# A change to a kernel

A Trainium2 kernel in raw Bass. Each change is traced through the code before it is run; then its result is given, and at the end why.

## The inputs

The reference program's inputs, by name, type and shape:

~~~text
x: float32 [12500, 256]
src: int32 [200000]
dst: int32 [200000]
edge_weight: float32 [200000]
L0_gnn_W: float32 [2, 4, 256, 32]
L0_gnn_b: float32 [2, 4, 32]
L0_gnn_att: float32 [1, 4, 64]
L0_gnn_scale: float32 [2, 4, 32]
L0_gnn_offset: float32 [2, 4, 32]
L1_gnn_W_msg: float32 [512, 256]
L1_gnn_b_msg: float32 [256]
L1_gnn_W_upd: float32 [512, 256]
L1_gnn_b_upd: float32 [256]
L1_gnn_gamma: float32 [256]
L1_gnn_beta: float32 [256]
~~~

## The kernel

This version passes the check below. Parts that the changes do not touch are left out, as marked.

~~~python
import concourse.bass as bass
from concourse import mybir
from contextlib import ExitStack
f32 = mybir.dt.float32
i32 = mybir.dt.int32
bf16 = mybir.dt.bfloat16
ALU = mybir.AluOpType
ACT = mybir.ActivationFunctionType
AX = mybir.AxisListType
N = 12500
E = 200000
NT = 98
NP = 49
# ... lines 14 to 16 left out
CROWS = 1664
NS = 1664
NGT = NS // 4
NG = 407
NC = 13
NB = 100
LANES = 125
COLS = 16
CAP = 48
PW = 5 * CAP + 2
# ... lines 27 to 49 stand in the diff
U_EDGE = {"u0": 12, "u1": 12}
U_ROOT = 2 + 16
# ... lines 52 to 55 left out
FIRSTS = [(2, c0, min(c0 + 4, NC)) for c0 in range(0, NC, 4)]
TABS = [(kind, c0, min(c0 + 4, NC)) for kind in range(2) for c0 in range(0, NC, 4)]
# ... lines 58 to 120 left out
def gnn(nc, x, xT, src, dst, srcB, dstB, ewB, dst0, W0, b0, att, scale, offset, Wm, bm, Wu, bu, gam, bet, cst, out):
    ctx = ExitStack()
    with ctx:
        def sb(name, shape, dt=f32):
            return ctx.enter_context(nc.sbuf_tensor(name, shape, dt))
        sems = {}
        def S(name):
            name = SHARED[name][0] if name in SHARED else name
            if name not in sems:
                sems[name] = ctx.enter_context(nc.semaphore("q_" + name))
            return sems[name]
        def base(name):
            return SHARED[name][1] if name in SHARED else 0
        def waitn(e, name, v):
            if not isinstance(v, int) or v > 0:
                e.wait_ge(S(name), v + base(name))
        def dram(name, shape, dt=f32):
            return nc.dram_tensor(name, shape, dt).ap()
        srcT = dram("d_src", (CROWS, 128), i32)
        dstT = dram("d_dst", (CROWS, 128), i32)
# ... lines 141 to 143 left out
        rows_l = d_l.rearrange("(a b) -> a b", b=256)
# ... lines 145 to 152 left out
        d_loc = dram("d_loc", (NS, 128))
        srcF, dstF = (t.rearrange("a b -> (a b)").rearrange("(a b c) -> a b c", b=128, c=1) for t in (srcT, dstT))
        big = sb("big", [128, NT + 1, 256])
# ... lines 156 to 165 left out
        zer = sb("zer", [128, 256])
        flg = sb("flg", [128, 1], i32)
        ident = c[:, C_ID:C_ID + 128]
        iota = c[:, C_IO:C_IO + 128]
        ltri = c[:, C_LT:C_LT + 128]
        ones = sb("ones", [128, 128])
        onesb = sb("onesb", [3, 128], bf16)
        b3 = sb("b3", [3, 3, 256], bf16)
# ... lines 174 to 177 left out
        A = sb("arena", [128, AW])
        small = sb("small", [128, 4, 112])
        wm = sb("wm", [128, 2, 512])
        wut = sb("wut", [128, 2, 256])
        bbt = sb("bbt", [128, 256])
        def carve(buf, start=0):
            at = [start]
            def take(*shape):
                n = 1
                for s in shape:
                    n *= s
                v = buf[:, at[0]:at[0] + n]
                at[0] += n
                assert at[0] <= buf.shape[1], at[0]
                if len(shape) == 1:
                    return v
                names = "abcd"[:len(shape)]
                return v.rearrange(f"p ({' '.join(names)}) -> p {' '.join(names)}",
                                   **{k: s for k, s in zip(names, shape)})
            return take
        PS = [ctx.enter_context(nc.psum_tensor(f"ps{i}", [128, 512], f32)) for i in range(8)]
        s_const, s_w, s_pad, s_tab, s_dl = (S(n) for n in ("const", "w", "pad", "tab", "dl"))
        s_A = S("A")
        s_Ap, s_At, s_tl = (S(n) for n in ("Ap", "At", "tl"))
# ... lines 202 to 208 left out
        def b16(v):
            return v.bitcast(bf16)
# ... lines 211 to 226 stand in the diff
        flat = big[:, :, :].rearrange("p a b -> p (a b)")
        take = carve(flat, 8000 + 3456 + 2 * NC * 128)
        tfp = grid(b16(take(1600)), 2)
        payp = b16(take(8000)).rearrange("p (c a t) -> p c a t", a=5, t=2)
# ... lines 231 to 235 left out
        take = carve(flat)
        OHS = [b16(take((NT * COLS + 32) // 2)) for _ in range(4)]
        LB = [b16(take(NT // 2)) for _ in range(2)]
        PR = [grid(b16(take(NT * COLS // 2)), NT) for _ in range(2)]
        EQ = [grid(b16(take(120)), COLS - 1) for _ in range(2)]
        RK = grid(b16(take(COLS)), 2)
# ... lines 242 to 247 stand in the diff
            return v.rearrange("p c (n t) -> p c n t", t=2)
        take = carve(A)
        padi = take(128).bitcast(i32)
        cnt = take(100)
        before = take(100)
        diag = take(100)
        thr, first, rows, part, lower, flag, wide = (take(1) for _ in range(7))
        ri = take(1).bitcast(i32)
        st, fi, la, nf, bA, bB, dC = (take(100) for _ in range(7))
        st_i, fi_i, la_i, le_i = (take(100).bitcast(i32) for _ in range(4))
        tS, cS, tfl = (take(NC) for _ in range(3))
        cI, tI = (take(NC).bitcast(i32) for _ in range(2))
        dbi = take(100).bitcast(i32)
        dbase = take(100)
        lim, tl, cm, ncnt, nrow, ovA, ovE, ovF, over = (take(1) for _ in range(9))
        offi = [take(1).bitcast(i32) for _ in range(4)]
        nci = take(1).bitcast(i32)
        nri = take(1).bitcast(i32)
        dg, nsr, fsl = (take(100) for _ in range(3))
        tSe, cSe, tfe = (take(NC) for _ in range(3))
# ... lines 268 to 274 stand in the diff
        TS = [take(2, 256) for _ in range(4)]
        UN = take(2, 128)
        srB = take(1600).bitcast(i32)
        dsB = take(1600).bitcast(i32)
        wB = take(1600)
        take = carve(A, 7680)
        gR = take(NC, 256)
        take = carve(A, 7680)
        edge = take(NC, 128)
        past = b16(take(NC * 64))
        take = carve(A, 11008)
# ... lines 286 to 288 left out
        take = carve(A)
# ... lines 290 to 307 left out
        take = carve(A)
# ... lines 309 to 311 left out
        take = carve(tabE[:, :, :, :].rearrange("p a b c -> p (a b c)"))
# ... lines 313 to 324 left out
        take = carve(big[:, :, :].rearrange("p a b -> p (a b)"))
# ... lines 326 to 355 left out
        block = ctx.enter_context(nc.Block())
# ... lines 357 to 359 left out
        def stored_p(e):
            e.wait_ge(S("b_s3"), 16 * NP)
        def stored_b(e):
            stored_own(e)
            stored_p(e)
            e.wait_ge(S("b_s1"), 16 * NP)
            e.wait_ge(S("b_s4"), 16 * NP)
# ... lines 367 to 369 left out
        def unsorted(e, name, body):
            r = e.alloc_register(name)
            e.load([r], flg[0:1, 0:1])
            with e.If_ne(r, 0):
# ... lines 374 to 414 stand in the diff
                    e.dma_start(buf[g % 4][:, :, 0:128 + LASTR],
                                xT.rearrange("(k p) n -> p k n", p=128)[:, :, j * 256:N]).then_inc(S(f"{p}_xt{g % 4}"), 16)
                else:
                    e.dma_start(buf[g % 4], xT.rearrange("(k p) n -> p k n", p=128)[:, :, bass.ds(j * 256, 256)])\
# ... lines 419 to 431 stand in the diff
                if q >= 0:
                    waitn(e, "a_gm", q + 1)
                    e.dma_start(pair(d_t, q), TS[q % 4]).then_inc(S(f"a_ts{q % 4}"), 16)
            drive(e, NP + 3, 4, load, tail=5)
            e.wait_ge(S("tb"), T_TILE)
            e.wait_ge(s_tl, 32)
            e.dma_start(d_tile.rearrange("c p -> p c"), tIe, allow_slow_non_contiguous=True).then_inc(s_tl, 16)
# ... lines 439 to 506 left out
        def _(e):
            e.memset(zer[:, :], 0.0).then_inc(s_pad, 1)
            e.memset(padi, -1).then_inc(s_pad, 1)
            e.memset(ones[:, :], 1.0).then_inc(s_pad, 1)
            e.wait_ge(s_A, A_ROW)
            e.indirect_dma_start(out=row_i[0:NT + 1, :], out_offset=None, in_=dst.rearrange("(p c) -> p c", p=125),
                                 in_offset=bass.IndirectOffsetOnAxis(ap=ri[0:NT + 1, :], axis=0)).then_inc(S("Ar"), 16)
            e.wait_ge(s_tab, 16 * 8)
            e.wait_ge(s_A, A_CHUNK)
            for k, (t, d) in enumerate(((dstF, gD.bitcast(i32)), (srcF, gS.bitcast(i32)))):
# ... lines 517 to 524 stand in the diff
                if not done(j, NB, 3):
                    waitn(e, "s_of", j - 2)
# ... lines 527 to 531 left out
            e.wait_ge(S("s_sc"), 16 * NB)
# ... lines 533 to 535 left out
            for cc in range(NC):
                e.indirect_dma_start(out=gR[:, cc, :], out_offset=None, in_=rows_l,
                                     in_offset=bass.IndirectOffsetOnAxis(ap=cIe[:, cc:cc + 1], axis=0)).then_inc(S(f"tg{cc // 4}"), 16)
# ... lines 539 to 548 left out
            waitn(e, "d_x", NP)
# ... lines 550 to 556 left out
            def slow():
                e.dma_start(uS[0:LANES, :], srcB).then_inc(S("u_l"), 16)
                e.dma_start(uD[0:LANES, :], dstB).then_inc(S("u_l"), 16)
# ... lines 560 to 598 left out
                e.dma_start(WU, Wu.rearrange("(k p) n -> p k n", p=128)).then_inc(S("u_w"), 16)
                e.dma_start(BB, bet.rearrange("(a n) -> a n", a=1).to_broadcast([128, 256])).then_inc(S("u_w"), 16)
# ... lines 601 to 612 left out
                looped(e, NT, final, tail=1)
                e.wait_ge(S("u_o"), 16 * NT)
# ... lines 615 to 624 stand in the diff
                    e.activation(tabS[:, c0 * 32:c1 * 32, :], v, ACT.Copy).then_inc(s_At, 1)
                else:
                    e.activation(tabK[:, c0 * 32:c1 * 32, :], v, ACT.Copy).then_inc(s_At, 1)
            def sort(j, g, i, a):
                h = g % 2
                if not done(j, NB):
                    waitn(e, "s_L", j + 1)
                    waitn(e, "s_pr", j - 1)
                    e.activation(LB[h][0:LANES, :], PS[h][0:LANES, 0:NT], ACT.Copy).then_inc(S("s_lb"), 1)
                    waitn(e, "s_F", j - 1)
                    e.activation(EQ[h][0:LANES], grid(PS[h][0:LANES, 256:496], COLS - 1), ACT.Square).then_inc(S("s_e2"), 1)
                    waitn(e, "s_e2", j + 1)
                    e.activation(EQ[h][0:LANES], EQ[h][0:LANES], ACT.Relu, scale=-1.0, bias=1.0).then_inc(S("s_eq"), 1)
                q = j - 2
                if 0 <= q < NP:
                    waitn(e, "a_re", q + 1)
                    waitn(e, "a_lk", q + 1)
                    for b in range(2):
                        for d in range(4):
                            v = e.activation(TS[q % 4][:, b, 128 + 32 * d:160 + 32 * d], TS[q % 4][:, b, 32 * d:32 * d + 32], ACT.Copy,
                                             scale=sm(q, 16 + 4 * b + d, 1))
                    v.then_inc(S("a_gm"), 1)
                if a:
                    waitn(e, f"a_ts{g}", 16 * uses(i, g, 4, 4))
                    waitn(e, "a_mm", j + 1)
                    e.activation(TS[g % 4][:, :, 0:128], q2(PS[6 + h][:, 0:256]), ACT.Relu).then_inc(S("a_re"), 1)
                if not done(j, NB, 2):
                    waitn(e, "s_run", q)
                    waitn(e, "s_of", q)
                    e.activation(over[0:NT, :], ends[0:NT, q:q + 1], ACT.Relu, scale=-1.0, bias=lim[0:NT, :]).then_inc(S("s_ov"), 1)
                    waitn(e, "s_ov", q + 1)
                    waitn(e, "s_sc", 16 * (q - 3))
                    e.activation(offi[q % 4][0:NT, :], over[0:NT, :], ACT.Identity, scale=-1.0, bias=lim[0:NT, :]).then_inc(S("s_of"), 1)
                    rec = REC[q % 4][0:NT].rearrange("p (r k) -> p r k", k=2)
                    waitn(e, "s_O", q + 1)
# ... lines 660 to 670 stand in the diff
                v = PS[n % 2][:, 0:(c1 - c0) * 128]
                if kind == 0:
                    e.activation(tabD[:, c0 * 32:c1 * 32, :], v.rearrange("p (a b) -> p a b", b=4), ACT.Copy).then_inc(S("ta"), 1)
                else:
                    e.activation(tabE[:, c0 * 32:c1 * 32, 1, :], v.rearrange("p (a b) -> p a b", b=4), ACT.Copy).then_inc(S("ta"), 1)
            e.wait_ge(S("tb"), T_DONE)
            e.activation(iotaP, iota, ACT.Copy).then_inc(S("e_io"), 1)
# ... lines 678 to 684 left out
            def own(j, o):
                if o == 1:
                    waitn(e, "d_mm", j + 1)
                    e.activation(FS(j), FS(j), ACT.Relu).then_inc(S("d_re"), 1)
# ... lines 689 to 695 left out
            def node(p, o):
# ... lines 697 to 706 left out
                if o == 12:
# ... lines 708 to 710 left out
                    for b in range(2):
                        e.activation(XN[:, b, :], X1[p % 2][:, b, :], ACT.Identity,
                                     bias=sb2(p, 104 + b, 1), scale=sb2(p, 102 + b, 1)).then_inc(S("b_nm"), 1)
# ... lines 714 to 744 left out
            def node1(p, o):
                u = UH[p % 3]
                if o == 1:
                    waitn(e, "g_mm", p)
                    waitn(e, "g_tr", p + 1)
                    for b in range(2):
                        a = e.activation(AT[:, 2 * b:2 * b + 2, :], q4(PG[:, :])[:, 2 * b:2 * b + 2, :], ACT.Copy,
                                         scale=has[:, 2 * p + b:2 * p + b + 1])
                    a.then_inc(S("g_at"), 1)
                if o == 4:
                    waitn(e, "g_h", p + 1)
                    e.activation(u, u, ACT.Relu).then_inc(S("g_re"), 1)
# ... lines 757 to 759 left out
                if o == 9:
                    waitn(e, "g_a1", 2 * (p + 1))
                    waitn(e, "g_rn", p + 1)
                    for b in range(2):
                        e.activation(u[:, b, :], u[:, b, :], ACT.Identity,
                                     bias=sm(p, 104 + b, 1), scale=sm(p, 102 + b, 1)).then_inc(S("g_n1"), 1)
# ... lines 766 to 768 left out
                if o == 16:
                    waitn(e, "g_rm", p + 1)
                    for b in range(2):
                        e.activation(u[:, b, :], u[:, b, :], ACT.Identity,
                                     bias=sm(p, 54 + b, 1), scale=sm(p, 52 + b, 1)).then_inc(S("g_n2"), 1)
            for g in range(F_END):
# ... lines 775 to 778 left out
                if g < NG:
                    waitn(e, "f_m", 2 * (g + 1))
                    e.activation(G1[g % 8], G1[g % 8], ACT.Relu).then_inc(S("f_re"), 1)
        @block.tensor
        def _(e):
            e.wait_ge(s_pad, 3)
            e.wait_ge(s_A, A_M)
# ... lines 786 to 802 stand in the diff
            def half(o, t, b, c0, n):
                for k in range(2):
# ... lines 805 to 811 stand in the diff
                    waitn(e, "s_lb", j - 1)
                    t = tfp[0:LANES, j * COLS:j * COLS + COLS, 0]
                    b15 = [LANES, COLS, COLS - 1]
# ... lines 815 to 835 left out
                if a:
                    waitn(e, "a_re", j - 1)
# ... lines 838 to 841 left out
                if not done(j, NB, 2):
                    waitn(e, "s_rec", j - 3)
                    waitn(e, "s_pay", j - 1)
                    for k in range(COLS):
                        for f, n, o in ((0, 2 + 2 * CAP, 0), (2 + 2 * CAP, 2 * CAP, 2), (2 + 4 * CAP, CAP, 2 + CAP)):
# ... lines 847 to 853 stand in the diff
            for cc in range(NC):
                m = e.matmul(PS[6][:, 2 + 2 * cc:4 + 2 * cc], past[0:NT - 1, cc * 128:(cc + 1) * 128], bet2[0:NT - 1, :], start=True, stop=True)
            m.then_inc(S("tp"), 1)
            for n, (kind, c0, c1) in enumerate(TABE):
                if kind == 0:
                    e.wait_ge(S(f"tg{c0 // 4}"), 16 * (c1 - c0))
                wait(e, S("ta"), n - 1)
                for cc in range(c0, c1):
                    m = e.transpose(PS[n % 2][:, (cc - c0) * 128:(cc - c0 + 1) * 128],
# ... lines 863 to 869 stand in the diff
                if o == 0:
                    waitn(e, "d_x", j - 1)
# ... lines 872 to 913 left out
            waitn(e, "b_pq", 3 * NP)
# ... lines 915 to 937 left out
            def node1(p, o):
                if o == 0:
                    waitn(e, "g_h", p)
                    waitn(e, "f_acc", min(LAST_ROW[p], 4 * NG))
                    for b in range(2):
                        for k in range(2):
                            m = e.transpose(PG[:, (2 * b + k) * 128:(2 * b + k + 1) * 128], big[:, 2 * p + b, k * 128:(k + 1) * 128], ident)
                    m.then_inc(S("g_tr"), 1)
# ... lines 946 to 952 stand in the diff
                    m.then_inc(S("g_mm"), 1)
            for g in range(F_END):
# ... lines 955 to 957 left out
            def slow():
# ... lines 959 to 969 left out
                def middle(j, g, i):
# ... lines 971 to 977 left out
                    bias(PS[3][:, 0:256], 1).then_inc(S("ump"), 1)
# ... lines 979 to 981 left out
                def final(j, g, i):
# ... lines 983 to 991 left out
                    bias(PS[5][:, 0:256], 2).then_inc(S("ufp"), 1)
# ... lines 993 to 995 left out
        def _(e):
            n = [0]
            def A1(ins):
# ... lines 999 to 1020 stand in the diff
            P1(e.tensor_copy(iotaB, iota))
            b15 = [128, COLS, COLS - 1]
            P1(e.tensor_tensor(msk, iota[:, 0:COLS - 1].unsqueeze(1).to_broadcast(b15),
                               iota[:, 0:COLS].unsqueeze(2).to_broadcast(b15), ALU.is_ge))
            P1(e.tensor_scalar(msk, msk, 1000.0, None, ALU.mult))
# ... lines 1026 to 1063 stand in the diff
                               accum_out=part[0:NT + 1, :]))
            A1(e.scalar_tensor_tensor(lower[0:NT + 1, :], rows[0:NT + 1, :], 1600.0, part[0:NT + 1, :], ALU.mult, ALU.add))
# ... lines 1066 to 1073 stand in the diff
            A1(e.tensor_scalar(bB[:, 0:NT], dC[:, 0:NT], 127.0, None, ALU.add))
            A1(e.tensor_copy(la_i[:, 0:NT], bB[:, 0:NT]))
            A1(e.tensor_scalar(le_i[:, 0:NT], la_i[:, 0:NT], 7, None, ALU.arith_shift_right))
# ... lines 1077 to 1104 left out
            A1(e.tensor_scalar(fsl[:, 0:NT], c[:, C_IO:C_IO + NT], -16.5, -27.5, ALU.mult, ALU.add))
            A1(e.tensor_tensor(fsl[:, 0:NT], fsl[:, 0:NT], a[:, 0:NT], ALU.add))
            A1(e.tensor_tensor(fsl[:, 0:NT], fsl[:, 0:NT], la[:, 0:NT], ALU.add))
# ... lines 1108 to 1120 stand in the diff
                P1(e.memset(OHS[g][:, NT * COLS:], 0.0))
            assert m[0] == S_PREP
            def sort(j, g, i, a):
# ... lines 1124 to 1129 stand in the diff
                    with nc.allow_low_precision("counts below 256"):
                        e.tensor_reduce(RK[L], grid(PS[2 + h][L, 0:7 * COLS], 7).unsqueeze(2).to_broadcast([LANES, COLS, 2, 7]),
                                        AX.X, ALU.add)\
                         .then_inc(S("s_rk"), 1)
                if not done(j, NB):
                    waitn(e, "s_O", j - 3)
                    b49 = [LANES, COLS, NT // 2, 2]
                    e.tensor_tensor(twos(ohs(OHS[g][L])), iotaB[L, 0:NT].rearrange("p (n t) -> p n t", t=2).unsqueeze(1).to_broadcast(b49),
                                    tfp[L, bass.ds(j * COLS, COLS), :].unsqueeze(2).to_broadcast(b49), ALU.is_equal).then_inc(S("s_oh"), 1)
                if 0 <= q < NP:
                    waitn(e, "a_ar", q)
                    waitn(e, "a_re", q + 1)
# ... lines 1142 to 1149 left out
                if not done(j, NB, 1):
                    waitn(e, "s_F", j - 2)
                    waitn(e, "s_lb", j)
                    e.tensor_tensor(PR[1 - h][L], ohs(OHS[(g - 1) % 4][L]),
                                    LB[1 - h][L, :].unsqueeze(1).to_broadcast([LANES, COLS, NT]), ALU.mult).then_inc(S("s_pr"), 1)
                if 0 <= q < NP:
                    waitn(e, "a_u", q + 1)
                    e.tensor_reduce(bh(sm(q, 0, 8)), h4(UN), AX.X, ALU.add).then_inc(S("a_ar"), 1)
                if not done(j, NB, 2):
# ... lines 1159 to 1161 left out
                    e.tensor_tensor(PAY[h][L, :, 2:PW].rearrange("p c (a n t) -> p c a n t", a=5, t=2),
                                    twos(OHR[L]).unsqueeze(2).to_broadcast(b5),
                                    payp[L, bass.ds((j - 2) * COLS, COLS)].unsqueeze(3).to_broadcast(b5), ALU.mult).then_inc(S("s_pay"), 1)
# ... lines 1165 to 1170 left out
            def T1(ins):
                m[0] += 1
                ins.then_inc(S("tb"), 1)
                e.wait_ge(S("tb"), m[0])
            B = slice(0, NT)
            e.wait_ge(S("s_run"), NB)
# ... lines 1177 to 1185 left out
            e.wait_ge(S("tp"), 1)
# ... lines 1187 to 1189 left out
            e.wait_ge(S("tp"), 2)
# ... lines 1191 to 1197 left out
            T1(e.tensor_reduce(cm[B], made[B], AX.X, ALU.max))
            T1(e.tensor_tensor(ovA[B], run[B], lim[B], ALU.is_gt))
            T1(e.scalar_tensor_tensor(ovs[B, 1:2], cm[B], float(CAP), ovA[B], ALU.is_gt, ALU.add))
# ... lines 1201 to 1211 stand in the diff
                w = sli[:, 0:(c1 - c0) * 128].rearrange("p (a b) -> p a b", b=4)
                T1(e.tensor_scalar(w, v, 14, None, ALU.arith_shift_right))
                T1(e.tensor_scalar(v, v, 16383, None, ALU.bitwise_and))
# ... lines 1215 to 1222 stand in the diff
            e.wait_ge(S("e_io"), 1)
            regs = [e.alloc_register(f"dvt{k}") for k in range(4)]
            def edge0(j, g, i):
# ... lines 1226 to 1230 left out
                if not done(j, NG):
                    e.tensor_tensor(OH[g % 2], iotaP.unsqueeze(1).to_broadcast(b4),
                                    tabE[:, j, 0, :].unsqueeze(2).to_broadcast(b4), ALU.is_equal).then_inc(S("e_oh"), 1)
# ... lines 1234 to 1239 left out
            def own(j, o):
                if o == 2:
# ... lines 1242 to 1244 left out
                    e.tensor_reduce(bh(so(j, 32, 8)), h4(FS(j)), AX.X, ALU.add).then_inc(S("d_hs"), 1)
                    waitn(e, "d_u", j + 1)
                    e.tensor_reduce(bh(so(j, 0, 8)), h4(US), AX.X, ALU.add).then_inc(S("d_ar"), 1)
# ... lines 1248 to 1373 left out
            def node1(p, o):
# ... lines 1375 to 1391 left out
                if o in (8, 15):
# ... lines 1393 to 1395 left out
                    waitn(e, names[1], p + 1)
                    e.scalar_tensor_tensor(sm(p, rn, 2), sm(p, at, 4).rearrange("p (b t) -> p b t", t=2)[:, :, 0], -1.0,
# ... lines 1398 to 1404 stand in the diff
                    e.wait_ge(S("g_x"), 16 * (p + 1))
                    waitn(e, "g_gm", p + 1)
# ... lines 1407 to 1422 left out
            def slow():
# ... lines 1424 to 1440 left out
                def norm(U, buf, to, n, eps):
# ... lines 1442 to 1445 left out
                    def wide(v):
# ... lines 1447 to 1537 left out
def constants():
# ... lines 1539 to 1542 left out
    c[:, C_IO:C_IO + 128] = p[None, :]
    c[:, C_LT:C_LT + 128] = p[None, :] < p[:, None]
# ... lines 1545 to 1550 stand in the diff
    import concourse.bacc as _bacc
    from concourse import mybir as _mybir
# ... lines 1553 to 1570 left out
~~~

## The check

Each version is built for the chip and then run in the instruction-level simulator with its race detector on. The run must end, and the outputs must be finite and agree with the reference within bounds. A version can fail by a data race, a semaphore race, a deadlock, NaN or inf, wrong values, a read of memory that it has not written, or a refusal by the build. The simulator fills memory that was never written with NaN and refuses most reads of bytes that still belong to an earlier tile.

## Change 1, to the kernel above

~~~diff
--- before.py
+++ after.py
@@ -27,23 +27,24 @@
 LROWS = 19
 LC = LROWS * 128
 ZROW = NT * LROWS
-C_ID, C_IO, C_LT, C_PID, C_STEP, C_DUMP = 0, 128, 256, 384, 385, 398
-CW = 399
+C_ID, C_IO, C_LT, C_PID, C_STEP, C_DUMP, C_BIG = 0, 128, 256, 384, 385, 398, 399
+CW = 400
 AW = 12032
 A_M = 3
 A_ROW = A_M + 2
-A_BIAS = A_ROW + 3 + 2 + 15 + 1
-A_CNT = A_BIAS + 4
+A_CNT = A_ROW + 2 + 5 + 4
 A_FLAG = A_CNT + 2
 A_TILE = A_FLAG + 8 + 14 + 2 + 4 + 1
 A_CHUNK = A_TILE + 4
-A_LOC = A_CHUNK + 10
-S_PREP = 9 + 13 + 6 + 2
+A_BIAS = A_CHUNK + 9 + 2 * 5 + 1
+A_LOC = A_BIAS + 1
+P_TILE, P_NODE, P_W1, P_DST, P_W2 = 10, 11, 12, 14, 16
+S_PREP = P_W2 + 2 + 6
 T_ENDS = 5
 T_STEP = T_ENDS + 4
 T_CHUNK = T_STEP + 2
 T_TILE = T_CHUNK + 1
-T_FLAG = T_TILE + 7
+T_FLAG = T_TILE + 7 + 5
 T_FIRST = T_FLAG + 4
 T_DONE = T_FIRST + 12 + 1
 U_KEYS = {"u0": 4, "u1": 3}
@@ -211,16 +212,16 @@
         def grid(v, n):
             return v.rearrange("p (a b) -> p a b", b=n)
         take = carve(big[:, :, :].rearrange("p a b -> p (a b)"))
-        dst_i = take(1600).bitcast(i32)
-        nxt_i = take(1600).bitcast(i32)
-        row_i = take(1600).bitcast(i32)
-        junk = take(1600)
-        junk2 = take(1600)
         brow = take(3, 256)
         bpart = take(3, 256)
         brem = take(3, 256)
         bsum = take(3, 256)
         bbf = take(3, 128).bitcast(bf16)
+        row_i = take(1600).bitcast(i32)
+        junk = take(1600)
+        junk2 = take(1600)
+        tileA = take(1600).bitcast(i32)
+        dst_i = take(1600).bitcast(i32)
         gS = take(NC, 128)
         gD = take(NC, 128)
         g13, h13 = (v[:, 0:NC * NT].rearrange("p (a b) -> p a b", a=NC) for v in (junk, junk2))
@@ -242,6 +243,9 @@
         OHR = grid(b16(take(CAP * COLS // 2)), CAP)
         PAY = [grid(b16(take(COLS * PW // 2)), PW) for _ in range(2)]
         REC = [take(2 * CAP) for _ in range(4)]
+        take(9856 - 9762)
+        take(1600)
+        vt = take(1600)
         def ohs(v):
             return v[:, 0:NT * COLS].rearrange("p (c n) -> p c n", n=NT)
         def twos(v):
@@ -268,7 +272,8 @@
         cIe, tIe = (take(NC).bitcast(i32) for _ in range(2))
         ends = take(NB + 1)
         made = take(NB)
-        acol, dcol, ovs = take(1), take(2), take(2)
+        acol, nxt_i, ovs = take(1), take(1).bitcast(i32), take(2)
+        take(1)
         top = 128 + 100 * 19 + 8 + 9 + 6 + NC * 10 + 2 * NB + 6
         take = carve(A, top)
         XT0 = [take(2, 256) for _ in range(4)]
@@ -374,41 +379,31 @@
                 body()
         @block.sync
         def _(e):
+            e.dma_start(c[:, :], cst).then_inc(s_const, 16)
             e.dma_start(dst_i[0:125, :], dst.rearrange("(p c) -> p c", p=125)).then_inc(s_dl, 16)
-            e.dma_start(nxt_i[0:124, :], dst[1:1 + 124 * 1600].rearrange("(p c) -> p c", p=124)).then_inc(s_dl, 16)
-            e.dma_start(nxt_i[124:125, 0:1599], dst[1 + 124 * 1600:E].rearrange("(a c) -> a c", a=1)).then_inc(s_dl, 16)
-            e.dma_start(nxt_i[124:125, 1599:1600], dst[E - 1:E].rearrange("(a c) -> a c", a=1)).then_inc(s_dl, 16)
-            e.dma_start(c[:, :], cst).then_inc(s_const, 16)
             e.dma_start(srB[0:LANES, :], srcB).then_inc(S("s_in"), 16)
-            e.dma_start(dsB[0:LANES, :], dstB).then_inc(S("s_in"), 16)
-            e.dma_start(wB[0:LANES, :], ewB).then_inc(S("s_in"), 16)
-            e.dma_start(dbi, dst0.rearrange("(a b) -> a b", a=1).to_broadcast([128, 100])).then_inc(S("s_in"), 16)
-            for t, s in ((srcT, src), (dstT, dst)):
+            for n, b in enumerate((b0.rearrange("(a o) h d -> a (o h d)", a=1), bm.rearrange("(a n) -> a n", a=1),
+                                   bu.rearrange("(a n) -> a n", a=1))):
+                e.dma_start(brow[0:3, n, :], b.to_broadcast([3, 256])).then_inc(S("s_br"), 16)
+            e.dma_start(wB[0:LANES, :], ewB).then_inc(S("s_inw"), 16)
+            for t, s in ((dstT, dst), (srcT, src)):
                 e.dma_start(t[0:1562, :], s[0:1562 * 128].rearrange("(a b) -> a b", b=128)).then_inc(s_tab, 16)
                 e.dma_start(t[1562:1563, 0:64], s[1562 * 128:E].rearrange("(a b) -> a b", a=1)).then_inc(s_tab, 16)
             e.wait_ge(s_pad, 3)
-            for t, q in ((srcT, zer[:, 0:128].bitcast(i32)), (dstT, padi)):
+            for t, q in ((dstT, padi), (srcT, zer[:, 0:128].bitcast(i32))):
                 e.dma_start(t[1562:1563, 64:128], q[0:1, 0:64]).then_inc(s_tab, 16)
                 e.dma_start(t[1563:1664, :], q[0:101, :]).then_inc(s_tab, 16)
-            e.dma_start(rows_l[0:14 * 128, :].rearrange("(b p) c -> p b c", p=128),
-                        zer[:, :].unsqueeze(1).to_broadcast([128, 14, 256])).then_inc(S("s_lz"), 16)
-            e.dma_start(rows_l[14 * 128:ZROW + 1, :], zer[0:ZROW + 1 - 14 * 128, :]).then_inc(S("s_lz"), 16)
-            for n, b in enumerate((b0.rearrange("(a o) h d -> a (o h d)", a=1), bm.rearrange("(a n) -> a n", a=1),
-                                   bu.rearrange("(a n) -> a n", a=1))):
-                e.dma_start(brow[0:3, n, :], b.to_broadcast([3, 256])).then_inc(s_w, 16)
+            e.dma_start(dsB[0:LANES, :], dstB).then_inc(S("s_ind"), 16)
+            e.dma_start(dbi, dst0.rearrange("(a b) -> a b", a=1).to_broadcast([128, 100])).then_inc(S("s_ind"), 16)
             for k in range(2):
                 for o in range(2):
                     e.dma_start(w0[:, k, o * 128:(o + 1) * 128].rearrange("p (h d) -> p h d", h=4),
                                 W0[o, :, k * 128:(k + 1) * 128, :].rearrange("h p d -> p h d")).then_inc(s_w, 16)
-            e.dma_start(wm[:, :, 0:256], Wm[0:256, :].rearrange("(k p) n -> p k n", p=128)).then_inc(s_w, 16)
-            e.dma_start(wm[:, :, 256:512], Wm[256:512, :].rearrange("(k p) n -> p k n", p=128)).then_inc(s_w, 16)
             for o in range(2):
                 e.dma_start(attb[:, o * 128:(o + 1) * 128].rearrange("p (h d) -> p h d", h=4),
                             att[0:1, :, o * 32:(o + 1) * 32].to_broadcast([128, 4, 32])).then_inc(s_w, 16)
             e.dma_start(scb[:, :], scale.rearrange("(a o) h d -> a (o h d)", a=1).to_broadcast([128, 256])).then_inc(s_w, 16)
             e.dma_start(ofb[:, :], offset.rearrange("(a o) h d -> a (o h d)", a=1).to_broadcast([128, 256])).then_inc(s_w, 16)
-            e.dma_start(wut[:, :, :], Wu[0:256, :].rearrange("(k p) n -> p k n", p=128)).then_inc(S("w2"), 16)
-            e.dma_start(bbt[:, :], bet.rearrange("(a n) -> a n", a=1).to_broadcast([128, 256])).then_inc(S("w2"), 16)
             def loadt(p, buf, j, g):
                 waitn(e, p + "_mm", j - 3)
                 if known(j, lambda j: j == NP - 1):
@@ -419,13 +414,24 @@
                      .then_inc(S(f"{p}_xt{g % 4}"), 16)
             loadt("a", XT0, 0, 0)
             loadt("a", XT0, 1, 1)
+            e.dma_start(rows_l[0:14 * 128, :].rearrange("(b p) c -> p b c", p=128),
+                        zer[:, :].unsqueeze(1).to_broadcast([128, 14, 256])).then_inc(S("s_lz"), 16)
+            e.dma_start(rows_l[14 * 128:ZROW + 1, :], zer[0:ZROW + 1 - 14 * 128, :]).then_inc(S("s_lz"), 16)
             e.wait_ge(s_A, A_TILE)
             e.dma_start(d_tile.rearrange("c p -> p c"), tI, allow_slow_non_contiguous=True).then_inc(s_tl, 16)
             e.wait_ge(s_tl, 16)
             e.dma_start(trow[:, :], d_tile).then_inc(s_tl, 16)
-            e.wait_ge(s_A, A_LOC)
-            e.dma_start(d_loc.rearrange("(c p) n -> p c n", p=128), gD).then_inc(S("lc"), 16)
+            e.dma_start(wm[:, :, 0:256], Wm[0:256, :].rearrange("(k p) n -> p k n", p=128)).then_inc(s_w, 16)
+            e.dma_start(wm[:, :, 256:512], Wm[256:512, :].rearrange("(k p) n -> p k n", p=128)).then_inc(s_w, 16)
+            e.dma_start(wut[:, :, :], Wu[0:256, :].rearrange("(k p) n -> p k n", p=128)).then_inc(S("w2"), 16)
+            e.dma_start(bbt[:, :], bet.rearrange("(a n) -> a n", a=1).to_broadcast([128, 256])).then_inc(S("w2"), 16)
+            e.dma_start(nxt_i[0:124, :], dst[1600:E].rearrange("(p c) -> p c", c=1600)[:, 0:1],
+                        allow_slow_non_contiguous=True).then_inc(s_dl, 16)
+            e.dma_start(nxt_i[124:125, :], dst[E - 1:E].rearrange("(a c) -> a c", a=1)).then_inc(s_dl, 16)
             def load(j, g, i):
+                if j == 8:
+                    e.wait_ge(s_A, A_LOC)
+                    e.dma_start(d_loc.rearrange("(c p) n -> p c n", p=128), gD).then_inc(S("lc"), 16)
                 if j + 2 < NP:
                     loadt("a", XT0, j + 2, g + 2)
                 q = j - 3
@@ -517,8 +523,6 @@
                 for cc in range(NC):
                     e.indirect_dma_start(out=d[:, cc, :], out_offset=None, in_=t,
                                          in_offset=bass.IndirectOffsetOnAxis(ap=cI[:, cc:cc + 1], axis=1)).then_inc(S(f"Ag{k}"), 16)
-            e.wait_ge(s_w, 16 * 13)
-            e.wait_ge(S("s_prep"), S_PREP)
             e.wait_ge(S("s_lz"), 32)
             def sort(j, g, i, a):
                 h = g % 2
@@ -615,10 +619,24 @@
             unsorted(e, "pool_u", slow)
         @block.scalar
         def _(e):
-            e.wait_ge(s_pad, 3)
-            for n, (kind, c0, c1) in enumerate(TABS + FIRSTS):
+            def doubled(v):
+                return v.unsqueeze(2).to_broadcast([LANES, NB * COLS, 2])
+            e.wait_ge(S("s_inw"), 16)
+            e.activation(payp[0:LANES, :, 1], doubled(wB[0:LANES]), ACT.Copy).then_inc(S("s_pc"), 1)
+            e.wait_ge(S("s_prep"), P_TILE)
+            e.activation(tfp[0:LANES], doubled(tileA[0:LANES]), ACT.Copy).then_inc(S("s_pc"), 1)
+            e.wait_ge(S("s_prep"), P_NODE)
+            e.activation(payp[0:LANES, :, 0], doubled(srB[0:LANES]), ACT.Relu, scale=16384.0, bias=c[0:LANES, C_BIG:C_BIG + 1]).then_inc(S("s_pc"), 1)
+            e.wait_ge(S("s_prep"), P_W1)
+            e.activation(payp[0:LANES, :, 3], doubled(wB[0:LANES]), ACT.Copy).then_inc(S("s_pc"), 1)
+            e.wait_ge(S("s_prep"), P_DST)
+            e.activation(payp[0:LANES, :, 2], doubled(dsB[0:LANES].bitcast(f32)), ACT.Copy).then_inc(S("s_pc"), 1)
+            e.wait_ge(S("s_prep"), P_W2)
+            e.activation(payp[0:LANES, :, 4], doubled(wB[0:LANES]), ACT.Copy).then_inc(S("s_pc"), 1)
+            def block(n):
+                kind, c0, c1 = (TABS + FIRSTS)[n]
                 e.wait_ge(s_Ap, n + 3)
-                v = PS[n % 2][:, 0:(c1 - c0) * 128].rearrange("p (a b) -> p a b", b=4)
+                v = PS[6 + n % 2][:, 0:(c1 - c0) * 128].rearrange("p (a b) -> p a b", b=4)
                 if kind == 0:
                     e.activation(tabN[:, c0 * 32:c1 * 32, :], v, ACT.Copy, scale=-1.0).then_inc(s_At, 1)
                 elif kind == 1:
@@ -660,11 +678,14 @@
                     e.activation(ends[0:NT, q + 1:q + 2], PS[4 + h][0:NT, 0:1], ACT.Identity, bias=ends[0:NT, q:q + 1]).then_inc(S("s_run"), 1)
                     e.activation(rec[:, :, 0], PS[4 + h][0:NT, 2:2 + CAP], ACT.Identity, bias=dbase[0:NT, q:q + 1])
                     e.activation(rec[:, :, 1], PS[4 + h][0:NT, 2 + CAP:2 + 2 * CAP], ACT.Copy).then_inc(S("s_rec"), 1)
+                if 0 <= j - 53 < len(TABS + FIRSTS):
+                    block(j - 53)
             sorting(e, sort)
             e.wait_ge(S("s_sc"), 16 * NB)
             e.wait_ge(S("s_run"), NB)
             e.wait_ge(S("lc"), 16)
-            for t0 in range(0, 55, 11):
+            e.wait_ge(s_Ap, 2 + len(TABS + FIRSTS))
+            for t0 in (0, 11, 22, 55, 66):
                 e.activation(big[:, t0:t0 + 11, :], zer[:, :].unsqueeze(1).to_broadcast([128, 11, 256]), ACT.Copy).then_inc(S("e_z"), 1)
             for n, (kind, c0, c1) in enumerate(TABE):
                 e.wait_ge(S("tp"), n + 3)
@@ -786,17 +807,17 @@
             e.matmul(PS[6][0:NT + 1, 0:1], before[0:125, 0:NT + 1], ones[0:125, 0:1], start=True, stop=True).then_inc(s_Ap, 1)
             e.wait_ge(s_const, 16)
             e.wait_ge(s_A, A_CNT)
-            e.matmul(PS[7][:, 0:NT + 1], ones[0:NT + 1, :], diag[0:NT + 1, 0:NT + 1], start=True, stop=True)
-            e.matmul(PS[7][:, NT + 1:NT + 2], ones[0:125, :], flag[0:125, :], start=True, stop=True).then_inc(s_Ap, 1)
-            for n, (kind, c0, c1) in enumerate(TABS + FIRSTS):
-                if c0 == 0 and kind < 2:
-                    e.wait_ge(s_A, (A_LOC, A_LOC + 1)[kind])
+            e.matmul(PS[7][:, 0:NT + 1], ones[0:NT + 1, :], diag[0:NT + 1, 0:NT + 1], start=True, stop=True).then_inc(s_Ap, 1)
+            def block(n):
+                kind, c0, c1 = (TABS + FIRSTS)[n]
+                e.wait_ge(s_A, A_LOC + 1)
+                waitn(e, "a_re", NP)
                 wait(e, s_At, n - 1)
                 for cc in range(c0, c1):
                     v = (gD, gS)[kind][:, cc, :] if kind < 2 else nf[:, cc:cc + 1].to_broadcast([128, 128])
-                    m = e.transpose(PS[n % 2][:, (cc - c0) * 128:(cc - c0 + 1) * 128], v, ident)
+                    m = e.transpose(PS[6 + n % 2][:, (cc - c0) * 128:(cc - c0 + 1) * 128], v, ident)
                 m.then_inc(s_Ap, 1)
-            e.wait_ge(s_w, 16 * 13)
+            e.wait_ge(s_w, 16 * 8)
             e.wait_ge(s_A, A_BIAS)
             def bias(o, n):
                 return e.matmul(o, onesb[0:3, :], b3[0:3, n, :], start=False, stop=True)
@@ -805,7 +826,6 @@
                     e.matmul(o, t[:, k, b * 128:(b + 1) * 128], w0[:, k, c0:c0 + 128], start=(k == 0), stop=False)
                 return e.matmul(o, onesb[0:3, :], b3[0:3, 0, c0:c0 + 128], start=False, stop=True)
             e.wait_ge(S("s_prep"), S_PREP)
-            e.wait_ge(s_At, len(TABS + FIRSTS))
             def sort(j, g, i, a):
                 h = g % 2
                 if not done(j, NB):
@@ -847,7 +867,11 @@
                             m = e.matmul(PS[4 + h][:, o:o + n], OHS[(g - 2) % 4][0:LANES, k * NT:k * NT + 128],
                                          PAY[h][0:LANES, k, f:f + n], start=(k == f == 0), stop=(k == COLS - 1 and n == CAP))
                     m.then_inc(S("s_O"), 1)
+                if 0 <= j - 52 < len(TABS + FIRSTS):
+                    block(j - 52)
             sorting(e, sort)
+            e.wait_ge(s_At, len(TABS + FIRSTS))
+            e.wait_ge(s_w, 16 * 10)
             e.wait_ge(S("tb"), T_ENDS)
             e.matmul(PS[6][0:NT, 0:1], upto[0:NT, 0:NT], ones[0:NT, 0:1], start=True, stop=True).then_inc(S("tp"), 1)
             e.wait_ge(S("tb"), T_STEP)
@@ -863,7 +887,8 @@
                                     gR[:, cc, :].rearrange("p (r k) -> p k r", k=2)[:, kind, :], ident)
                 m.then_inc(S("tp"), 1)
             e.wait_ge(S("tb"), T_FLAG)
-            e.matmul(PS[6][:, 32:33], ones[0:NT, :], ovs[0:NT, 0:1], start=True, stop=True).then_inc(S("tp"), 1)
+            e.matmul(PS[6][:, 32:33], ones[0:NT, :], ovs[0:NT, 0:1], start=True, stop=False)
+            e.matmul(PS[6][:, 32:33], ones[0:125, :], flag[0:125, :], start=False, stop=True).then_inc(S("tp"), 1)
             e.wait_ge(S("tb"), T_DONE)
             e.wait_ge(S("w2"), 32)
             def own(j, o):
@@ -946,7 +971,7 @@
                 if o == 2:
                     waitn(e, "g_at", p + 1)
                     if p == 0:
-                        e.wait_ge(s_w, 16 * 15)
+                        e.wait_ge(s_w, 16 * 12)
                     for b in range(2):
                         for k in range(2):
                             m = e.matmul(PG[:, b * 256:(b + 1) * 256], AT[:, 2 * b + k, :], WUB[:, k, :], start=(k == 0), stop=(k == 1))
@@ -999,22 +1024,14 @@
                 n[0] += 1
                 ins.then_inc(s_A, 1)
                 e.wait_ge(s_A, n[0])
-            e.wait_ge(s_const, 16)
-            A1(e.tensor_scalar(thr, c[:, C_PID:C_PID + 1], 128.0, None, ALU.mult))
-            e.wait_ge(s_dl, 64)
-            A1(e.tensor_copy(first[0:125, :], dst_i[0:125, 0:1]))
-            A1(e.tensor_scalar(before[0:125, :], c[0:125, C_IO:C_IO + 100], 128.0, first[0:125, :], ALU.mult, ALU.is_gt))
-            assert n[0] == A_M
-            e.wait_ge(s_Ap, 1)
-            A1(e.tensor_scalar(rows[0:NT + 1, :], PS[6][0:NT + 1, 0:1], -1.0, 0.0, ALU.add, ALU.max))
-            A1(e.tensor_copy(ri[0:NT + 1, :], rows[0:NT + 1, :]))
-            assert n[0] == A_ROW
             m = [0]
             def P1(ins):
                 m[0] += 1
                 ins.then_inc(S("s_prep"), 1)
                 e.wait_ge(S("s_prep"), m[0])
             L = slice(0, LANES)
+            e.wait_ge(s_const, 16)
+            A1(e.tensor_scalar(thr, c[:, C_PID:C_PID + 1], 128.0, None, ALU.mult))
             P1(e.tensor_copy(ltb, ltri))
             P1(e.tensor_copy(idb, ident))
             P1(e.tensor_scalar(ngb, ident, -1.0, None, ALU.mult))
@@ -1026,38 +1043,29 @@
             P1(e.tensor_scalar(tl, c[:, C_PID:C_PID + 1], float(LC), None, ALU.mult))
             P1(e.tensor_copy(ends[:, 0:1], tl))
             P1(e.tensor_scalar(lim, tl, float(LC - CAP), None, ALU.add))
-            e.wait_ge(S("s_in"), 64)
-            P1(e.tensor_scalar(junk[L].bitcast(i32), srB[L], 7, None, ALU.arith_shift_right))
-            b2t = [LANES, NB * COLS, 2]
-            def doubled(v):
-                return v.unsqueeze(2).to_broadcast(b2t)
-            P1(e.tensor_copy(tfp[L], doubled(junk[L].bitcast(i32))))
-            P1(e.tensor_scalar(junk[L].bitcast(i32), srB[L], 127, None, ALU.bitwise_and))
-            P1(e.tensor_scalar(payp[L, :, 0], doubled(junk[L].bitcast(i32)), 1.0, 16384.0, ALU.add, ALU.mult))
-            P1(e.tensor_copy(dbase, dbi))
-            b100 = [LANES, NB, COLS]
-            P1(e.tensor_tensor(grid(junk2[L], COLS), grid(dsB[L], COLS), dbase[L].unsqueeze(2).to_broadcast(b100), ALU.subtract))
-            P1(e.tensor_copy(payp[L, :, 2], doubled(junk2[L])))
-            P1(e.tensor_scalar(junk[L], junk2[L], 255.0, 0.0, ALU.is_gt, ALU.add, accum_out=wide[L]))
-            P1(e.tensor_copy(payp[L, :, 1], doubled(wB[L])))
-            P1(e.tensor_tensor(junk[L], wB[L], payp[L, :, 1, 0], ALU.subtract))
-            P1(e.tensor_copy(payp[L, :, 3], doubled(junk[L])))
-            P1(e.tensor_tensor(junk2[L], junk[L], payp[L, :, 3, 0], ALU.subtract))
-            P1(e.tensor_copy(payp[L, :, 4], doubled(junk2[L])))
-            A1(e.tensor_tensor(junk[0:125, :], dst_i[0:125, :], nxt_i[0:125, :], ALU.is_gt))
-            A1(e.tensor_reduce(flag[0:125, :], junk[0:125, :], AX.X, ALU.add))
-            A1(e.tensor_tensor(flag[0:125, :], flag[0:125, :], wide[0:125, :], ALU.add))
-            e.wait_ge(s_w, 16 * 13)
-            A1(e.memset(onesb[:, :], 1.0))
-            A1(e.memset(bsum[0:3], 0.0))
-            for k in range(3):
+            e.wait_ge(s_dl, 16)
+            A1(e.tensor_copy(first[0:125, :], dst_i[0:125, 0:1]))
+            A1(e.tensor_scalar(before[0:125, :], c[0:125, C_IO:C_IO + 100], 128.0, first[0:125, :], ALU.mult, ALU.is_gt))
+            assert n[0] == A_M
+            e.wait_ge(s_Ap, 1)
+            A1(e.tensor_scalar(rows[0:NT + 1, :], PS[6][0:NT + 1, 0:1], -1.0, 0.0, ALU.add, ALU.max))
+            A1(e.tensor_copy(ri[0:NT + 1, :], rows[0:NT + 1, :]))
+            assert n[0] == A_ROW
+            e.wait_ge(S("s_in"), 16)
+            P1(e.tensor_scalar(tileA[L], srB[L], 7, None, ALU.arith_shift_right))
+            assert m[0] == P_TILE
+            P1(e.tensor_scalar(srB[L], srB[L], 127, None, ALU.bitwise_and))
+            assert m[0] == P_NODE
+            def split(k):
                 A1(e.tensor_copy(bbf[0:3], brow[0:3]))
                 A1(e.tensor_copy(bpart[0:3], bbf[0:3]))
                 A1(e.tensor_tensor(brow[0:3], brow[0:3], bpart[0:3], ALU.subtract))
                 A1(e.tensor_scalar(brem[0:3], bpart[0:3], c[0:3, C_ID + k:C_ID + k + 1], None, ALU.mult))
                 A1(e.tensor_tensor(bsum[0:3], bsum[0:3], brem[0:3], ALU.add))
-            A1(e.tensor_copy(b3[:, :, :], bsum[0:3]))
-            assert n[0] == A_BIAS
+            A1(e.memset(onesb[:, :], 1.0))
+            A1(e.memset(bsum[0:3], 0.0))
+            e.wait_ge(S("s_br"), 48)
+            split(0)
             e.wait_ge(S("Ar"), 16)
             A1(e.tensor_copy(junk2[0:NT + 1, :], row_i[0:NT + 1, :]))
             A1(e.tensor_scalar(junk[0:NT + 1, :], junk2[0:NT + 1, :], thr[0:NT + 1, :], 0.0, ALU.is_lt, ALU.add,
@@ -1066,8 +1074,8 @@
             A1(e.tensor_scalar(diag[0:NT + 1, :], c[0:NT + 1, C_ID:C_ID + 100], lower[0:NT + 1, :], None, ALU.mult))
             assert n[0] == A_CNT
             e.wait_ge(s_Ap, 2)
-            A1(e.tensor_copy(st, PS[7][:, 0:100]))
-            A1(e.tensor_copy(st_i, st))
+            A1(e.tensor_copy(st[:, 0:NT + 1], PS[7][:, 0:NT + 1]))
+            A1(e.tensor_copy(st_i[:, 0:NT + 1], st[:, 0:NT + 1]))
             assert n[0] == A_FLAG
             A1(e.tensor_tensor(dC[:, 0:NT], st[:, 1:NT + 1], st[:, 0:NT], ALU.subtract))
             A1(e.tensor_scalar(has[:, :], dC[:, 0:NT], 0.0, None, ALU.is_gt))
@@ -1108,13 +1116,31 @@
             A1(e.tensor_reduce(ovF, fsl[:, 0:NT], AX.X, ALU.max))
             A1(e.tensor_scalar(ovF, ovF, 0.0, None, ALU.is_gt))
             A1(e.tensor_scalar(tfl, tS, 128.0, None, ALU.mult))
+            e.wait_ge(S("s_pc"), 1)
+            P1(e.tensor_tensor(wB[L], wB[L], payp[L, :, 1, 0], ALU.subtract))
+            assert m[0] == P_W1
+            e.wait_ge(S("s_ind"), 32)
+            P1(e.tensor_copy(dbase, dbi))
+            b100 = [LANES, NB, COLS]
+            P1(e.tensor_tensor(grid(dsB[L].bitcast(f32), COLS), grid(dsB[L], COLS), dbase[L].unsqueeze(2).to_broadcast(b100), ALU.subtract))
+            assert m[0] == P_DST
+            P1(e.tensor_scalar(junk[L], dsB[L].bitcast(f32), 255.0, 0.0, ALU.is_gt, ALU.add, accum_out=wide[L]))
+            split(1)
+            e.wait_ge(S("s_pc"), 4)
+            P1(e.tensor_tensor(wB[L], wB[L], payp[L, :, 3, 0], ALU.subtract))
+            assert m[0] == P_W2
+            split(2)
+            A1(e.tensor_copy(b3[:, :, :], bsum[0:3]))
+            assert n[0] == A_BIAS
             P1(e.tensor_scalar(tSe, c[:, C_STEP:C_STEP + NC], c[:, C_PID:C_PID + 1], None, ALU.subtract))
             P1(e.tensor_tensor(edge, iota.unsqueeze(1).to_broadcast([128, NC, 128]), tSe.unsqueeze(2).to_broadcast([128, NC, 128]), ALU.add))
-            e.wait_ge(S("Ag0"), 16 * NC)
-            A1(e.tensor_tensor(gD, gD.bitcast(i32), tfl.unsqueeze(2).to_broadcast([128, NC, 128]), ALU.subtract))
-            assert n[0] == A_LOC
-            e.wait_ge(S("Ag1"), 16 * NC)
-            A1(e.tensor_copy(gS, gS.bitcast(i32)))
+            def edges_in():
+                e.wait_ge(S("Ag0"), 16 * NC)
+                A1(e.tensor_tensor(gD, gD.bitcast(i32), tfl.unsqueeze(2).to_broadcast([128, NC, 128]), ALU.subtract))
+                assert n[0] == A_LOC
+                e.wait_ge(S("Ag1"), 16 * NC)
+                A1(e.tensor_copy(gS, gS.bitcast(i32)))
+            e.wait_ge(S("s_pc"), 6)
             for h in range(2):
                 P1(e.memset(PAY[h][:, :, 0:2], 1.0))
             for g in range(4):
@@ -1124,6 +1150,8 @@
                 h = g % 2
                 q = j - 1
                 f = TS[q % 4][:, :, 0:128]
+                if j == 5:
+                    edges_in()
                 if not done(j, NB, 2):
                     waitn(e, "s_or", j - 2)
                     waitn(e, "s_F", j - 1)
@@ -1201,11 +1229,17 @@
             T1(e.scalar_tensor_tensor(ovE[B], c[B, C_PID:C_PID + 1], -16.5, acol[B], ALU.mult, ALU.add))
             T1(e.tensor_scalar(ovE[B], ovE[B], 27.5, None, ALU.is_gt))
             T1(e.tensor_tensor(ovs[B, 0:1], ovE[B], ovs[B, 1:2], ALU.add))
+            e.wait_ge(S("lc"), 16)
+            e.wait_ge(s_dl, 48)
+            e.wait_ge(s_Ap, 2 + len(TABS + FIRSTS))
+            D = slice(0, 125)
+            T1(e.tensor_tensor(vt[D, 0:1599], dst_i[D, 0:1599], dst_i[D, 1:1600], ALU.is_gt))
+            T1(e.tensor_reduce(part[D, :], vt[D, 0:1599], AX.X, ALU.add))
+            T1(e.tensor_tensor(flag[D, :], dst_i[D, 1599:1600], nxt_i[D, :], ALU.is_gt))
+            T1(e.tensor_tensor(flag[D, :], flag[D, :], part[D, :], ALU.add))
+            T1(e.tensor_tensor(flag[D, :], flag[D, :], wide[D, :], ALU.add))
             assert m[0] == T_FLAG
             e.wait_ge(S("s_sc"), 16 * NB)
-            e.wait_ge(S("lc"), 16)
-            for t0 in range(55, NT + 1, 11):
-                e.tensor_copy(big[:, t0:t0 + 11, :], zer[:, :].unsqueeze(1).to_broadcast([128, 11, 256])).then_inc(S("e_z"), 1)
             for n, (c0, c1) in enumerate(PARTS):
                 e.wait_ge(S("ta"), 2 * n + 1 if c1 < NC else len(TABE))
                 v = tabD[:, c0 * 32:c1 * 32, :]
@@ -1215,8 +1249,10 @@
                 T1(e.tensor_scalar(v, v, float(NROW - 1), None, ALU.min))
                 T1(e.tensor_scalar(tabE[:, c0 * 32:c1 * 32, 0, :], w, -1.0, None, ALU.add))
                 assert n or m[0] == T_FIRST
+                t0 = (33, 44, 77, 88)[n]
+                e.tensor_copy(big[:, t0:t0 + 11, :], zer[:, :].unsqueeze(1).to_broadcast([128, 11, 256])).then_inc(S("e_z"), 1)
             e.wait_ge(S("tp"), 3 + len(TABE))
-            T1(e.scalar_tensor_tensor(flg[:, :], PS[6][:, 32:33], st[:, NT + 1:NT + 2], ovF, ALU.add, ALU.add))
+            T1(e.tensor_tensor(flg[:, :], PS[6][:, 32:33], ovF, ALU.add))
             assert m[0] == T_DONE
             e.wait_ge(s_tl, 64)
             e.wait_ge(S("e_z"), 9)
@@ -1398,7 +1434,7 @@
                                            sm(p, rc, 2), ALU.mult, ALU.mult).then_inc(S(names[2]), 1)
                 if o == 10:
                     if p == 0:
-                        e.wait_ge(s_w, 16 * 15)
+                        e.wait_ge(s_w, 16 * 12)
                     waitn(e, "g_n1", 2 * (p + 1))
                     e.tensor_tensor(u, u, bc2(GM), ALU.mult).then_inc(S("g_gm"), 1)
                 if o == 11:
@@ -1545,6 +1581,7 @@
     c[:, C_PID] = p
     c[:, C_STEP:C_STEP + NC] = p[:, None] + 128 * np.arange(NC, dtype=np.float32)[None, :]
     c[:, C_DUMP] = NROW + p
+    c[:, C_BIG] = 16384
     return c
 def kernel(**inputs):
     import numpy as _np
~~~

### Trace

1. Hunks in order.
 - Constants: C_BIG column, new `A_*`, `P_*`, `S_PREP` and `T_FLAG` counts.
 - `big` carve: bias rows move to 0, `tileA` is new, `dst_i` moves to 9856.
 - Sort carve: pad, a hole for `dst_i`, and `vt`.
 - Arena A: `nxt_i` becomes one column in place of `dcol`.
 - Sync: DMAs reordered; semaphores `s_br`, `s_inw`, `s_ind` are new; `wm` loads move behind A_TILE; the `d_loc` store moves into `load` at j == 8.
 - Pool: waits on `s_w` and `s_prep` removed.
 - Scalar: six activations build `tfp` and `payp`, counted by `s_pc`; `block(n)` runs in the sort loop on PS[6]/PS[7]; zero-fill rows are split differently.
 - Tensor: the flag matmul moves into the `tp` group; `block(n)`; `s_w` waits of 8, 10 and 12 DMAs.
 - Vector: prep reordered and done in place, `edges_in` at j == 5, order check moved to the T phase, zero fills moved into the PARTS loop.
 - Constants function: column C_BIG is filled.

2. Counts on `s_prep`. `ltb`, `idb`, `ngb`, `iotaB`, `msk` twice, `tl`, `ends`, `lim` make 9; `tileA` 10; the masked `srB` 11; `wB` 12; `dbase` 13; `dsB` 14; `wide` 15; `wB` 16; `tSe` and `edge` 18; two PAY and four OHS memsets 24. S_PREP = 16 + 2 + 6 = 24. It closes.

3. Counts on `s_A`. A_M is 3 and A_ROW is 5. Two memsets, `split(0)` with 5 and four more give A_CNT = 16. After A_CHUNK stand the 9 that remained of the old 10, then two splits and `b3`: A_BIAS. `gD` makes A_LOC. It closes. The T phase adds five instructions, matching `+ 5`.

4. Space in `big`. Bias 0..3456, `row_i` to 5056, `junk` to 6656, `junk2` to 8256, `tileA` to 9856, `dst_i` to 11456, `gS` to 13120, `gD` to 14784, where `tfp` begins. The sort carve reaches 4866 after PR, 5122 after RK, 5506 after OHR, 9378 after PAY, 9762 after REC. The pad ends at 9856, so `dst_i` survives the sort. `vt` is 11456..13056, inside `gS`; it is written after `e.wait_ge(s_Ap, 2 + len(TABS + FIRSTS))`, when the transposes have read `gS`. Closed.

5. Zero fills. Scalar takes rows 0..32 and 55..76, Vector 33..54 and 77..98. All 99 rows are covered in nine increments. Scalar's row 55 starts at 14080, inside `gD`; the waits on `lc` and `s_Ap` cover both its readers. `dst_i` lies in Vector's rows and is read earlier under T1 waits. Closed.

6. `nxt_i`. `dst[1600:E]` is 124 × 1600, column 0, so partition p gets dst[1600(p+1)]; partition 124 gets the last value. The `s_dl` waits are 16, then 48; the later DMAs are issued after A_TILE, which Vector reaches after its wait for 16. No mix is possible.

7. `block(n)`. Tensor runs it at j = 52 + n for n = 0..11, Scalar at 53 + n. Scalar waits `s_Ap` n + 3; Tensor waits `s_At` n - 1 and `a_re` NP = 49. The dependencies point backwards, so no cycle shows. The body of `sorting` is left out.

8. `s_w`. Eight DMAs are issued first: four W0, two att, scale and offset. Then, after A_TILE, come two `wm` DMAs on the same semaphore. Tensor waits `e.wait_ge(s_w, 16 * 8)`. Does anything hold the `wm` DMAs until that wait has passed? The printed A_TILE chain needs `s_Ap` 2, which Tensor increments before its `s_w` wait, and Vector's own `s_w` wait is gone. The Trainium skill's DMA page says completion is not FIFO per issuing engine and that two DMAs in flight on one semaphore can fill each other's count. On the printed lines nothing orders the increments from `wm` after Tensor's wait for the 128. In ordinary timing the eight finish far earlier, since A_TILE lies behind a long chain. This stays a possible semaphore race.

9. In-place prep in arena A. top = 128 + 1900 + 8 + 9 + 6 + 130 + 200 + 6 = 2387. XT0 takes 2048, to 4435; TS 2048, to 6483; UN 256, to 6739. `srB` is 6739..8339, `dsB` 8339..9939, `wB` 9939..11539. `edge` is carved at 7680 with 13 × 128 = 1664 columns: 7680..9344. It overlaps `srB` in 7680..8339 and `dsB` in 8339..9344.

10. Who still reads `dsB` when `edge` is written? Scalar's order on `s_pc` is: 1 `payp` 1, 2 `tfp`, 3 `payp` 0 from `srB`, 4 `payp` 3 from `wB`, 5 `payp` 2 from `dsB`, 6 `payp` 4. Vector waits `e.wait_ge(S("s_pc"), 4)`, then subtracts into `wB` (P_W2), runs `split(2)` and writes `b3`, `tSe` and `edge`. Only after that comes `e.wait_ge(S("s_pc"), 6)`. The value 4 orders the `srB` read but not the fifth activation, `payp[0:LANES, :, 2]` from `doubled(dsB...)`. The waits between, on `s_A` and `s_prep`, are for Vector's own increments. So the write of `edge` on partitions 0..124 is unordered against Scalar's read of columns 8339..9344. Before the change Vector did all the reads of `dsB` itself, under P1 waits.

11. Could timing hide it? The activation covers 3200 elements per lane, near 2.8 µs, starting at P_DST; Vector has the `wide` pass and two splits before `edge`. The bytes would probably be right, yet no semaphore orders them, and a race detector judges by ordering.

12. Other places. The flag matmuls accumulate into one PS[6] column with start, then stop, K = 98 and 125. `Relu(16384 x + 16384)` equals the old (x + 1) · 16384 for x in 0..127. PAY memsets over `tileA` come after `s_pc` 6. Later readers of the unwritten column `st[:, 99]` could only be in omitted lines.

13. Ranking. The `edge` write against the `dsB` read is missing an order on every schedule and is fully visible. The `s_w` wait is the second doubt: it comes earlier in the program but depends on how DMA increments on one queue are judged. Values and liveness look sound. The forecast is a data race in arena A.

Verdict before the run: it fails with a data race (chance of passing: 17 in 100).

### Result

The version failed with a data race.

~~~text
RaceCondition: Single-core race (core 0)
WRITE(arena) without proper synchronization with prior op READ(arena) which is Activation instruction #5, but this WRITE is only synchronized with Activation instructions through #4.
Prior Instruction I-13649 : ACT Activation wait:S[q_s_prep]>=14 out=[dt.bfloat16@big_set+32772:[[50688, 125], [10, 1600], [1, 2]]] in=[dt.float32@arena_set+8339:[[12032, 125], [1, 1600], [0, 2]], 0, 1, 0] func=ActivationFunctionType.Copy  update:S[q_s_pc]++1
Current Instruction I-61928 : DVE TensorTensor wait:S[q_s_prep]>=17 out=[dt.float32@arena_set+7680:[[12032, 128], [1, 1664]]] in=[dt.float32@cstb_set+128:[[400, 128], [0, 13], [1, 128]], dt.float32@arena_set+2116:[[12032, 128], [1, 13], [0, 128]]] op=AluOpType.add  update:S[q_s_prep]++1
~~~

## Trying a fix

Step 10 found it: Activation #5 reads `dsB` at arena 8339, while the `edge` write at 7680 is synchronized only through #4. A repair can make Vector wait for `s_pc` 5 before `edge`. Step 8's `s_w` doubt gets the matching cure: Sync waits for 128 before `wm`.

~~~diff
--- before.py
+++ after.py
@@ -422,4 +422,5 @@
             e.wait_ge(s_tl, 16)
             e.dma_start(trow[:, :], d_tile).then_inc(s_tl, 16)
+            e.wait_ge(s_w, 16 * 8)
             e.dma_start(wm[:, :, 0:256], Wm[0:256, :].rearrange("(k p) n -> p k n", p=128)).then_inc(s_w, 16)
             e.dma_start(wm[:, :, 256:512], Wm[256:512, :].rearrange("(k p) n -> p k n", p=128)).then_inc(s_w, 16)
@@ -1133,4 +1134,5 @@
             A1(e.tensor_copy(b3[:, :, :], bsum[0:3]))
             assert n[0] == A_BIAS
+            e.wait_ge(S("s_pc"), 5)
             P1(e.tensor_scalar(tSe, c[:, C_STEP:C_STEP + NC], c[:, C_PID:C_PID + 1], None, ALU.subtract))
             P1(e.tensor_tensor(edge, iota.unsqueeze(1).to_broadcast([128, NC, 128]), tSe.unsqueeze(2).to_broadcast([128, NC, 128]), ALU.add))
~~~

The fifth `s_pc` increment follows the `dsB` read, so `edge` is ordered after it. The activation needs only P_DST, which Vector has passed, so no cycle arises. The eight `s_w` loads precede the new Sync wait without depending on it, and the `wm` increments follow the counted ones. No count or space changes. The main risk is a later fault that the race hid, likely around left-out users of the arena or the later `s_w` loads. Chance of passing: 70 in 100.

The patched version passed the check.

The run confirms the two waits together, and nothing was run on a chip. The patch cures the `edge` fault, and by the ordering rule it closes the `s_w` doubt of step 8, which no run reported. It orders slightly more than needed: `tSe` also waits, though only `edge` overlaps `dsB`. Sync's wait puts the `wm` loads, and all that Sync issues behind them, after the first eight `s_w` loads.

## Why change 1 failed

The deciding rule is the check's: a write must be ordered after an earlier read of the same bytes, and a count of 4 on `s_pc` says nothing of the fifth read. Before the change Vector read `dsB` itself, and `P1` waited on each such instruction. The Trainium skill's architecture page says that the engines run in parallel and that unsynced concurrent access is a real hazard, so the chip lacks the order too.

The trace in hindsight. The forecast was right. Step 10 decided it, on the addresses of step 9, which recount.

Step 8's `s_w` doubt looks at Tensor's wait alone: on the printed lines the `wm` increments were not ordered after it. The failing run stopped at `edge` and did not report it, and the patched version passed with Sync's wait for 128 added. Step 11's timing is an estimate, not run. Steps 3 and 7 rest partly on left-out lines (those after `A_CHUNK`, the body of `sorting`), and step 12 leaves `st` column 99 to such lines. The patched version raised no fault there.

To carry over. When a read moves to another engine and leaves its old engine's completion waits, find every later write to the same columns, through any buffer carved over them. Check that it is ordered after that very read, by a wait for its count or through other waits; an earlier increment of the same semaphore does not give that order.
